# A change to a kernel

A Trainium2 kernel in raw Bass. Each change is traced through the code before it is run; then its result is given, and at the end why.

## The inputs

From the reference program:

~~~python
kernel_name = 'mk_cond_resid_d4_seqx_r8_a8b869'
~~~

The reference program's inputs, by name, type and shape:

~~~text
x: float32 [8, 128, 512]
itok_Bx16_0_63: int32 [8, 16]
itok_B_207_1644: int32 [8]
condB_coeff: float32 [8]
itok_B_2_6: int32 [8]
itok_B_3_7: int32 [8]
mask_Bx4096x4096_ik1: int32 [8, 512, 512]
L0_cond_Wq: float32 [4096, 512]
L0_cond_Wk: float32 [1024, 512]
L0_cond_Wv: float32 [1024, 512]
L0_cond_Wo: float32 [512, 4096]
L0_cond_q_norm_w: float32 [128]
L0_cond_k_norm_w: float32 [128]
L0_cond_k_cache: float32 [64, 32, 8, 128]
L0_cond_v_cache: float32 [64, 32, 8, 128]
L1_cond_W: float32 [512, 512]
L1_cond_b: float32 [512]
L2_cond_W_gate: float32 [1376, 512]
L2_cond_W_up: float32 [1376, 512]
L2_cond_W_down: float32 [512, 1376]
L2_cond_A_gate: float32 [1, 16, 16, 512]
L2_cond_B_gate: float32 [1, 16, 1376, 16]
L2_cond_A_up: float32 [1, 16, 16, 512]
L2_cond_B_up: float32 [1, 16, 1376, 16]
L2_cond_A_down: float32 [1, 16, 16, 1376]
L2_cond_B_down: float32 [1, 16, 512, 16]
L3_cond_weight: float32 [8, 512, 512]
~~~

## The kernel

This version passes the check below. Parts that the changes do not touch are left out, as marked.

~~~python
from contextlib import ExitStack
import numpy as np
import concourse.bass as bass
from concourse import mybir
F32 = mybir.dt.float32
F32R = mybir.dt.float32r
BF16 = mybir.dt.bfloat16
I32 = mybir.dt.int32
U32 = mybir.dt.uint32
ALU = mybir.AluOpType
ACT = mybir.ActivationFunctionType
P = 128
B, S, DM = 8, 128, 512
DC = DM // P
D = 128
HK, G = 8, 4
# ... lines 17 to 19 left out
KEYS = L + S
# ... lines 21 to 25 left out
F = 1376
FC = -(-F // P)
FR = F - (FC - 1) * P
NFREE = 512
FN = [(n, min(NFREE, F - n)) for n in range(0, F, NFREE)]
RANK = 16
# ... lines 32 to 39 left out
def three_pass(pe, out, l_hi, l_lo, r_hi, r_lo, first, last):
    pe.matmul(out, l_hi, r_hi, start=first, stop=False)
    pe.matmul(out, l_hi, r_lo, start=False, stop=False)
    return pe.matmul(out, l_lo, r_hi, start=False, stop=last)
def wait_apart(eng, sem, count, passed):
    eng.wait_ge(sem, count)
    if not isinstance(count, int):
        eng.sem_inc(passed, 1)
def make_identity(nc, pool, ident, step):
    pool.memset(ident, 0.0).then_inc(step, 1)
# ... lines 50 to 56 stand in the diff
        def sem(name):
            return ctx.enter_context(nc.semaphore(name))
        ps = ctx.enter_context(nc.psum_tensor("at_ps", [P, 8 * NFREE], F32))
        def bank(n, cols=NFREE):
            return ps[:, n * NFREE:n * NFREE + cols]
        SCORE_PARTS = [(0, KEYS // 2), (KEYS // 2, KEYS)]
        def slot(h):
            at = 2 * (h % 2) * NFREE + NFREE - SCORE_PARTS[1][0]
# ... lines 65 to 71 stand in the diff
        wkv_raw = sb("wkv_raw", [P, 2, DM])
        wo_raw = sb("wo_raw", [P, DC, G * D])
        wqT_hi = sb("wqT_hi", [P, DC, G * D], F32R)
# ... lines 75 to 77 left out
        woT_hi = sb("woT_hi", [P, G, DM], F32R)
        woT_lo = sb("woT_lo", [P, G, DM], F32R)
# ... lines 80 to 83 left out
        mask = sb("mask", [P, B, KEYS], BF16)
# ... lines 85 to 129 left out
        x_loaded = sem("x_loaded")
        small_loaded = sem("small_loaded")
        ident_step = sem("ident_step")
# ... lines 133 to 139 left out
        xT_hi_done = sem("xT_hi_done")
        xT_done = sem("xT_done")
# ... lines 142 to 184 left out
        oT_hi_done = sem("oT_hi_done")
        oT_done = sem("oT_done")
        y_in_psum = sem("y_in_psum")
# ... lines 188 to 194 stand in the diff
            return g * (B * per) + (b * per + k)
        def following(g, b):
            return (g, b + 1) if b + 1 < B else (g + 1, 0)
# ... lines 198 to 205 left out
        def _(sp):
            sp.dma_start(xres[:], x.rearrange("b s d -> s b d")).then_inc(x_loaded, 16)
            sp.dma_start(seq_i[:], seqlens.rearrange("(o b) -> o b", o=1).broadcast_to([P, B])).then_inc(small_loaded, 16)
            sp.dma_start(table_sb, block_table.rearrange("(o b) n -> o (b n)", o=1).broadcast_to([P, B * NPP])).then_inc(small_loaded, 16)
            sp.dma_start(qw_sb, qw.rearrange("(o d) -> o d", o=1).broadcast_to([P, D])).then_inc(small_loaded, 16)
            sp.dma_start(kw_sb, kw.rearrange("(o d) -> o d", o=1).broadcast_to([P, D])).then_inc(small_loaded, 16)
            sp.dma_start(invf_sb, inv_freq.rearrange("(o d) -> o d", o=1).broadcast_to([P, HALF])).then_inc(small_loaded, 16)
            def load_qkv(g):
                sp.dma_start(wq_raw[:], wq[bass.ds(g * (G * D), G * D), :].rearrange("(e p) d -> p e d", p=P)).then_inc(wqkv_loaded, 16)
                sp.dma_start(wkv_raw[:, 0, :], wk[bass.ds(g * D, D), :]).then_inc(wqkv_loaded, 16)
                sp.dma_start(wkv_raw[:, 1, :], wv[bass.ds(g * D, D), :]).then_inc(wqkv_loaded, 16)
            def load_wo(g):
                sp.dma_start(wo_raw[:], wo[:, bass.ds(g * (G * D), G * D)].rearrange("(n p) e -> p n e", p=P)).then_inc(wo_loaded, 16)
            load_qkv(0)
            load_wo(0)
            with sp.Fori(0, HK - 1) as g:
                sp.wait_ge(wqkv_in_psum, g * QKV_GROUPS + QKV_GROUPS)
# ... lines 223 to 232 stand in the diff
            pool.wait_ge(ident_step, 2)
            pool.iota(tok_i[:], pattern=[[0, 1]], base=0, channel_multiplier=1).then_inc(iota_done, 1)
            pool.iota(key_no_i, pattern=[[1, L]], base=0, channel_multiplier=0).then_inc(iota_done, 1)
# ... lines 236 to 238 left out
            pool.memset(mask[:, :, L:KEYS], 0.0).then_inc(iota_done, 1)
# ... lines 240 to 248 left out
            def next_head(g):
                wait_apart(pool, idx_ready, upto(g, B - 1, 1, 1), pool_passed)
                pool.tensor_scalar(head_no[:], head_no[:], 1.0, None, ALU.add).then_inc(head_step, 1)
            def start_gather(g, b):
                wait_apart(pool, head_step, g + 1, pool_passed)
                indices(b).then_inc(idx_ready, 1)
                wait_apart(pool, idx_ready, upto(g, b, 1, 1), pool_passed)
            def rotate_k(g, b):
                pool.wait_ge(k_turned, upto(g, b, 1, 1))
                pool.tensor_tensor(k_rot[:, 0:HALF], u_k[:, 0:HALF], w_k[:, HALF:D], ALU.subtract)
                pool.tensor_tensor(k_rot[:, HALF:D], u_k[:, HALF:D], w_k[:, 0:HALF], ALU.add).then_inc(k_rot_done, 1)
# ... lines 260 to 322 left out
        def _(act):
# ... lines 324 to 329 left out
            def hi(out, src, ready, count, done):
                act.wait_ge(ready, count)
                act.activation(out, src, ACT.Copy).then_inc(done, 1)
# ... lines 333 to 456 left out
            def lo(out, src, hi_part, hi_done, count, done):
                dve.wait_ge(hi_done, count)
                dve.tensor_tensor(out, src, hi_part.bitcast(F32), ALU.subtract).then_inc(done, 1)
# ... lines 460 to 571 left out
        def _(pe):
# ... lines 573 to 747 left out
                    times_v(g, b, 4)
            group(0, True, False)
            with pe.Fori(1, HK - 1) as g:
# ... lines 751 to 890 stand in the diff
        def sem(name):
            return ctx.enter_context(nc.semaphore("sw_" + name))
        ps = ctx.enter_context(nc.psum_tensor("sw_ps", [P, 8, NFREE], F32))
        ident = sb("ident", [P, P])
        gT_hi = sb("gT_hi", [P, DC, F], F32R)
        gT_lo = sb("gT_lo", [P, DC, F], F32R)
        uT_hi = sb("uT_hi", [P, DC, F], F32R)
        uT_lo = sb("uT_lo", [P, DC, F], F32R)
        dT_hi = sb("dT_hi", [P, FC, DM], F32R)
        dT_lo = sb("dT_lo", [P, FC, DM], F32R)
# ... lines 901 to 914 stand in the diff
            block = prep.enter_context(nc.Block())
# ... lines 916 to 944 stand in the diff
                for t in range(len(tiles)):
                    hi, _, src = place(t)
                    act.wait_ge(tile_in_psum, t + 1)
                    act.activation(hi, src, ACT.Copy).then_inc(tile_hi_done, 1)
            @block.vector
            def _(dve):
                for t in range(len(tiles)):
                    hi, lo, src = place(t)
                    dve.wait_ge(tile_hi_done, t + 1)
                    dve.tensor_tensor(lo, src, hi.bitcast(F32), ALU.subtract).then_inc(tile_done, 1)
# ... lines 955 to 972 stand in the diff
        tgu = sb("tgu", [R2, S], F32R)
        bguT = sb("bguT", [R2, F], F32R)
        T_LO = [slice(r, r + RANK) for r in (0, R2 // 2)]
        B_LO = [slice(r, r + RANK) for r in (2 * RANK, R2 // 2 + 2 * RANK)]
        adT = sb("adT", [P, FC, 2, RANK], F32R)
        td_hi = sb("td_hi", [2 * RANK, S], F32R)
        td_lo = sb("td_lo", [2 * RANK, S], F32R)
        bdT_hi = sb("bdT_hi", [2 * RANK, DM], F32R)
        bdT_lo = sb("bdT_lo", [2 * RANK, DM], F32R)
        w_raw = [sb(f"w_raw{j}", [P, DC, P]) for j in range(2)]
        wT_hi = sb("wT_hi", [P, DC, DM], F32R)
        wT_lo = sb("wT_lo", [P, DC, DM], F32R)
# ... lines 985 to 987 left out
        pool_passed = sem("pool_passed")
        sp_passed = sem("sp_passed")
        x_loaded = sem("x_loaded")
        lora_loaded = sem("lora_loaded")
        res_loaded = sem("res_loaded")
        w_loaded = [sem(f"w_loaded{j}") for j in range(2)]
        in_psum = sem("in_psum")
        hi_done = sem("hi_done")
        out_done = sem("out_done")
# ... lines 997 to 1000 left out
        pe_passed = sem("pe_passed")
        added = sem("added")
# ... lines 1003 to 1009 stand in the diff
        TURN = ADAPTER + FIRST
        LAST = ADAPTER + [ACT0, ACT1, ACT2, TD]
        TAIL = ADAPTER
        BANKS = [4, 5, 7]
        DOWN_BANK = 6
        def before(i, turn):
            if turn is AHEAD:
                return 0
            if turn is FIRST:
                return len(AHEAD)
            if turn is TAIL:
                return before(B - 1, LAST) + len(LAST)
            return (i - 1) * len(TURN) + (len(AHEAD) + len(FIRST))
        def number(i, step, turn):
            return before(i, turn) + turn.index(step)
        def step_bank(step, turn):
            first = 0 if turn is not AHEAD else 1
            return BANKS[(first + turn.index(step)) % 3]
        def leaving(step, turn):
            bk = ps[:, step_bank(step, turn), :]
            flat = lambda t: t.rearrange("p c s -> p (c s)")
            def whole(src, hi, lo, scale=1.0):
                return src, hi, scale, [(src, hi, lo)]
            if step in (ACT0, ACT1, ACT2):
                n = [ACT0, ACT1, ACT2].index(step)
                cs = slice(4 * n, min(4 * n + 4, FC))
# ... lines 1036 to 1045 left out
            if step in (BGU0, BGU1, BGU2):
                n, k = FN[[BGU0, BGU1, BGU2].index(step)]
                at = slice(n, n + k)
# ... lines 1049 to 1058 left out
        def _(sp):
            def load_next(i):
                sp.dma_start(x_next[:], x[bass.ds(i, 1)].rearrange("o s d -> (o s) d")).then_inc(x_loaded, 16)
                r = sp.value_load(lora_idx.rearrange("(o b) -> o b", o=1)[:, bass.ds(i, 1)], min_val=0, max_val=15)
                for m, (a, b_) in enumerate(((a_gate, b_gate), (a_up, b_up))):
                    for n in range(REPS - 1):
                        at = (m * REPS + n) * RANK
# ... lines 1066 to 1104 left out
        def _(pool):
# ... lines 1106 to 1108 left out
            pool.memset(act_t[:, F:FPAD], 0.0).then_inc(zeroed, 1)
            def repeat_ranks(loaded):
                wait_apart(pool, lora_loaded, loaded * 192 + 192, pool_passed)
                for m in range(2):
                    pool.tensor_copy(bgu_rep[:, :, m, :, :], bgu_raw[:, :, m, :].unsqueeze(2).broadcast_to([P, FC, REPS, RANK])).then_inc(repeated, 1)
                pool.tensor_copy(bd_rep[:], bd_raw[:].unsqueeze(2).broadcast_to([P, DC, 2, RANK])).then_inc(repeated, 1)
# ... lines 1115 to 1117 left out
            with pool.Fori(1, B - 1) as i:
                wait_apart(pool, in_psum, before(i, TURN), pool_passed)
                repeat_ranks(i + 1)
        @block.scalar
        def _(act):
            def hi(i, steps, turn):
                for step in steps:
                    if step in turn:
                        src, out_hi, scale, _ = leaving(step, turn)
                        act.wait_ge(in_psum, number(i, step, turn) + 1)
                        act.activation(out_hi, src, ACT.Copy, scale=scale).then_inc(hi_done, 1)
            def silu_of(i, n):
                at, k = FN[n]
                act.wait_ge(gu_in_psum, i * len(FN) + n + 1)
                act.activation(act_t[:, at:at + k], ps[:, 2 * (n % 2), 0:k], ACT.Silu).then_inc(silu_done, 1)
            def batch(i, turn):
                silu_of(i, 0)
                hi(i, (W0, W1, Z), turn)
# ... lines 1136 to 1142 stand in the diff
                batch(i, TURN)
            batch(B - 1, LAST)
            hi(B, TAIL, TAIL)
        @block.vector
        def _(dve):
            def lo(i, steps, turn):
                for step in steps:
                    if step in turn:
                        _, _, scale, parts = leaving(step, turn)
                        dve.wait_ge(hi_done, number(i, step, turn) + 1)
                        for src, h, out_lo in parts:
                            ins = dve.scalar_tensor_tensor(out=out_lo, in0=src, scalar=scale, in1=h.bitcast(F32), op0=ALU.mult, op1=ALU.subtract)
                        ins.then_inc(out_done, 1)
            def times_up(i, n):
                at, k = FN[n]
                dve.wait_ge(silu_done, i * len(FN) + n + 1)
                dve.tensor_tensor(act_t[:, at:at + k], ps[:, 2 * (n % 2) + 1, 0:k], act_t[:, at:at + k], ALU.mult).then_inc(act_done, 1)
            def finish(i):
                dve.wait_ge(product_done, i + 1)
                dve.tensor_tensor(x_res[:], ps[:, DOWN_BANK, :], x_res[:], ALU.add).then_inc(result_done, 1)
            def batch(i, turn):
                times_up(i, 0)
                lo(i, (W0, W1, Z), turn)
                times_up(i, 1)
                lo(i, (W2, W3, ACT0), turn)
                times_up(i, 2)
# ... lines 1169 to 1175 stand in the diff
                lo(i, (BD,), turn)
            dve.wait_ge(zeroed, 4)
            lo(0, AHEAD, AHEAD)
            batch(0, FIRST)
            with dve.Fori(1, B - 1) as i:
                batch(i, TURN)
            batch(B - 1, LAST)
# ... lines 1183 to 1185 left out
        def _(pe):
            def parts_done(i, step, turn):
                pe.wait_ge(out_done, number(i, step, turn) + 1)
            def free_bank(i, step, turn):
                k = turn.index(step)
                if turn is not AHEAD or k >= 3:
                    wait_apart(pe, out_done, number(i, step, turn) - (2 if k >= 2 else 1), pe_passed)
            def act_transposed(i, step, turn):
                n = [ACT0, ACT1, ACT2].index(step)
                pe.wait_ge(act_done, i * len(FN) + n + 1)
# ... lines 1196 to 1200 left out
            def next_transposed(i, step, turn, loaded):
                if step == X:
                    pe.wait_ge(x_loaded, loaded * 16 + 16)
                if step == AGU:
                    pe.wait_ge(lora_loaded, loaded * 192 + 192)
                if step in (BGU0, BD):
                    pe.wait_ge(repeated, loaded * 3 + 3)
                free_bank(i, step, turn)
                bk = ps[:, step_bank(step, turn), :]
                if step == X:
                    for c in range(DC):
                        ins = pe.transpose(bk[:, c * S:(c + 1) * S], x_next[:, c * P:(c + 1) * P], ident[:])
                elif step == AGU:
                    for c in range(DC):
                        ins = pe.transpose(bk[:, c * R2:(c + 1) * R2], agu_raw[:, c * P:(c + 1) * P], ident[0:R2, 0:R2])
                elif step in (BGU0, BGU1, BGU2):
                    n, k = FN[[BGU0, BGU1, BGU2].index(step)]
                    for at in range(n, n + k, P):
                        rows = min(P, F - at)
                        src = bgu_rep[0:rows, at // P].rearrange("p m t r -> p (m t r)")
                        ins = pe.transpose(bk[:, at - n:at - n + rows], src, ident[0:rows, 0:rows])
                elif step == AD:
                    for c in range(FC):
                        ins = pe.transpose(bk[:, c * RANK:(c + 1) * RANK], ad_raw[:, c * P:(c + 1) * P], ident[0:RANK, 0:RANK])
                else:
                    for c in range(DC):
                        src = bd_rep[:, c].rearrange("p t r -> p (t r)")
                        ins = pe.transpose(bk[0:2 * RANK, c * P:(c + 1) * P], src, ident[:])
                ins.then_inc(in_psum, 1)
            def adapter_transposed(i, step, turn):
# ... lines 1231 to 1237 left out
                for n in range(DC):
                    src = x_res[:, n * P:(n + 1) * P] if step == Z else w_raw[c % 2][:, n, :]
                    ins = pe.transpose(bk[:, n * P:(n + 1) * P], src, ident[:])
                ins.then_inc(in_psum, 1)
            def adapter_product(i, turn):
# ... lines 1243 to 1246 left out
                ins.then_inc(product_done, 1)
            def into_ranks(i, turn):
                parts_done(i, AGU, turn)
                free_bank(i, TGU, turn)
                for c in range(DC):
                    ins = three_pass(pe, ps[:, step_bank(TGU, turn), 0:S], aguT_hi[:, c, :], aguT_lo[:, c, :],
                                     xT_hi[:, c, :], xT_lo[:, c, :], c == 0, c == DC - 1)
                ins.then_inc(in_psum, 1)
            def gate_up(i, n):
                at, k = FN[n]
                cols = slice(at, at + k)
                if n == 2:
                    pe.wait_ge(act_done, i * len(FN) + 1)
                for m, (wh, wl) in enumerate(((gT_hi, gT_lo), (uT_hi, uT_lo))):
                    bk = ps[:, 2 * (n % 2) + m, 0:k]
                    for c in range(DC):
                        three_pass(pe, bk, xT_hi[:, c, :], xT_lo[:, c, :], wh[:, c, cols], wl[:, c, cols], c == 0, False)
# ... lines 1264 to 1269 stand in the diff
                    for step in (W0, W1, Z):
                        adapter_transposed(i, step, turn)
                gate_up(i, 1)
                if turn is not FIRST:
                    for step in (W2, W3):
                        adapter_transposed(i, step, turn)
                act_transposed(i, ACT0, turn)
                gate_up(i, 2)
# ... lines 1278 to 1291 stand in the diff
                    rows = P if c < FC - 1 else FR
                    ranks = adT[0:rows, c, :, :].rearrange("p t r -> p (t r)")
                    at = ps[0:2 * RANK, step_bank(TD, turn), 0:S]
# ... lines 1295 to 1312 stand in the diff
                else:
                    next_transposed(0, step, AHEAD, 0)
# ... lines 1315 to 1327 stand in the diff
        "L2_cond_A_gate", "L2_cond_B_gate", "L2_cond_A_up", "L2_cond_B_up", "L2_cond_A_down", "L2_cond_B_down",
        "L3_cond_weight"]
def kernel(**inputs):
# ... lines 1331 to 1334 left out
    for name in _INS:
        a = np.ascontiguousarray(inputs[name])
        arrays[f"in_{name}"] = a
        t[name] = nc.dram_tensor(f"in_{name}", a.shape, mybir.dt.from_np(a.dtype), kind="ExternalInput").ap()
# ... lines 1339 to 1351 stand in the diff
~~~

## The check

Each version is built for the chip and then run in the instruction-level simulator with its race detector on. The run must end, and the outputs must be finite and agree with the reference within bounds. A version can fail by a data race, a semaphore race, a deadlock, NaN or inf, wrong values, a read of memory that it has not written, or a refusal by the build. The simulator fills memory that was never written with NaN and refuses most reads of bytes that still belong to an earlier tile.

## Change 1, to the kernel above

~~~diff
--- before.py
+++ after.py
@@ -50,7 +50,7 @@
     pool.wait_ge(step, 1)
     pool.affine_select(out=ident, in_=ident, compare_op=ALU.not_equal, fill=1.0, base=0,
                        pattern=[[-1, P]], channel_multiplier=1).then_inc(step, 1)
-def attention(nc, x, block_table, seqlens, wq, wk, wv, wo, qw, kw, k_cache, v_cache, inv_freq, x_out):
+def attention(nc, x, block_table, seqlens, wq, wk, wv, wo, qw, kw, k_cache, v_cache, inv_freq, xres):
     with ExitStack() as ctx:
         def sb(name, shape, dt=F32):
             return ctx.enter_context(nc.sbuf_tensor("at_" + name, shape, dt))
@@ -65,7 +65,6 @@
             return ps[:, at:at + KEYS]
         Q_BANK, KV_BANK, A_BANK, B_BANK, O_BANK = 4, 5, 6, 7, 3
         ident = sb("ident", [P, P])
-        xres = sb("xres", [P, B, DM])
         xT_hi = sb("xT_hi", [P, DC, B * S], F32R)
         xT_lo = sb("xT_lo", [P, DC, B * S], F32R)
         wq_raw = sb("wq_raw", [P, G, DM])
@@ -188,7 +187,6 @@
         y_bank_free = sem("y_bank_free")
         pool_passed = sem("pool_passed")
         dve_passed = sem("dve_passed")
-        stored = sem("stored")
         QKV_GROUPS, WO_GROUPS = DC + DC // 2, G
         WEIGHT_BANKS = [A_BANK, B_BANK]
         def upto(g, b, per, k=0):
@@ -223,10 +221,6 @@
                 sp.wait_ge(wo_in_psum, g * WO_GROUPS + WO_GROUPS)
                 load_qkv(g + 1)
                 load_wo(g + 1)
-            for b in range(B):
-                sp.wait_ge(y_bank_free, 1 + upto(HK - 1, b, 1, 1))
-                sp.dma_start(x_out[b], xres[:, b, :]).then_inc(stored, 16)
-            sp.wait_ge(stored, 16 * B)
         @block.gpsimd
         def _(pool):
             make_identity(nc, pool, ident[:], ident_step)
@@ -751,140 +745,209 @@
                 group(g, False, False)
             group(HK - 1, False, True)
             output(HK, 0, range(G))
-def dense_signed(nc, x, w, bias, coeff, mask, x_out):
+def dense_signed(nc, xres, w, bias, coeff, mask, x_out):
     with ExitStack() as ctx:
         def sb(name, shape, dt=F32):
             return ctx.enter_context(nc.sbuf_tensor("ds_" + name, shape, dt))
         def sem(name):
-            return ctx.enter_context(nc.semaphore(name))
+            return ctx.enter_context(nc.semaphore("ds_" + name))
         ps = ctx.enter_context(nc.psum_tensor("ds_ps", [P, 8, NFREE], F32))
-        X_BANK, OUT_BANK, W_BANK = 0, 2, 4
+        X_BANK, DENSE_BANK, SIGN_BANK, W_BANK = 0, 2, 4, 4
         ident = sb("ident", [P, P])
         w_raw = sb("w_raw", [P, DC, DM])
-        wT = sb("wT", [P, DC, DM])
+        wT_hi = sb("wT_hi", [P, DC, DM], F32R)
+        wT_lo = sb("wT_lo", [P, DC, DM], F32R)
         bias_sb = sb("bias_sb", [P, DM])
         coeff_sb = sb("coeff_sb", [P, B])
-        coeff2 = sb("coeff2", [P, B])
-        neg_coeff = sb("neg_coeff", [P, B])
-        x_raw = [sb(f"x_raw{j}", [P, DM]) for j in range(2)]
-        x_bias = [sb(f"x_bias{j}", [P, DM]) for j in range(2)]
+        zero = sb("zero", [P, DM])
+        x_copy = sb("x_copy", [P, B, DM])
+        x_sum = sb("x_sum", [P, B])
+        sign_bias = sb("sign_bias", [P, B])
         mask_raw = [sb(f"mask_raw{j}", [P, DC, DM], I32) for j in range(2)]
         xT_hi = [sb(f"xT_hi{j}", [P, DC, S], F32R) for j in range(2)]
         xT_lo = [sb(f"xT_lo{j}", [P, DC, S], F32R) for j in range(2)]
-        both = [sb(f"both{j}", [P, DC, DM]) for j in range(2)]
+        x_in = [sb(f"x_in{j}", [P, DM]) for j in range(2)]
+        x_bias = [sb(f"x_bias{j}", [P, DM]) for j in range(2)]
+        signed = [sb(f"signed{j}", [P, DM]) for j in range(2)]
         m_hi = [sb(f"m_hi{j}", [P, DC, DM], F32R) for j in range(2)]
         m_lo = [sb(f"m_lo{j}", [P, DC, DM], F32R) for j in range(2)]
-        result = sb("result", [P, B, DM])
-        ident_step = sem("ds_ident_step")
-        w_loaded = sem("ds_w_loaded")
-        small_loaded = sem("ds_small_loaded")
-        x_loaded = [sem(f"ds_x_loaded{j}") for j in range(2)]
-        mask_loaded = [sem(f"ds_mask_loaded{j}") for j in range(2)]
-        w_in_psum = sem("ds_w_in_psum")
-        wT_done = sem("ds_wT_done")
-        coeff_ready = sem("ds_coeff_ready")
-        x_in_psum = sem("ds_x_in_psum")
-        xT_hi_done = sem("ds_xT_hi_done")
-        xT_done = sem("ds_xT_done")
-        x_bias_done = sem("ds_x_bias_done")
-        both_done = sem("ds_both_done")
-        m_hi_done = sem("ds_m_hi_done")
-        m_done = sem("ds_m_done")
-        product_done = sem("ds_product_done")
-        added = sem("ds_added")
-        stored = sem("ds_stored")
+        ident_step = sem("ident_step")
+        w_loaded = sem("w_loaded")
+        small_loaded = sem("small_loaded")
+        mask_loaded = [sem(f"mask_loaded{j}") for j in range(2)]
+        w_in_psum = sem("w_in_psum")
+        wT_hi_done = sem("wT_hi_done")
+        wT_done = sem("wT_done")
+        sums_done = sem("sums_done")
+        sign_bias_done = sem("sign_bias_done")
+        x_copied = sem("x_copied")
+        x_in_psum = sem("x_in_psum")
+        xT_hi_done = sem("xT_hi_done")
+        xT_done = sem("xT_done")
+        x_bias_done = sem("x_bias_done")
+        m_hi_done = sem("m_hi_done")
+        m_done = sem("m_done")
+        pool_passed = sem("pool_passed")
+        dense_done = sem("dense_done")
+        sign_done = sem("sign_done")
+        signed_done = sem("signed_done")
+        dense_added = sem("dense_added")
+        added = sem("added")
+        stored = sem("stored")
         PAIRS = B // 2
         block = ctx.enter_context(nc.Block())
         @block.sync
         def _(sp):
+            def load_mask(i, j):
+                sp.dma_start(mask_raw[j][:], mask[bass.ds(i, 1)].rearrange("o (c p) n -> p (o c) n", p=P)).then_inc(mask_loaded[j], 16)
             sp.dma_start(w_raw[:], w.rearrange("(c p) i -> p c i", p=P)).then_inc(w_loaded, 16)
             sp.dma_start(bias_sb[:], bias.rearrange("(o d) -> o d", o=1).broadcast_to([P, DM])).then_inc(small_loaded, 16)
             sp.dma_start(coeff_sb[:], coeff.rearrange("(o b) -> o b", o=1).broadcast_to([P, B])).then_inc(small_loaded, 16)
-            def load_x(i, j):
-                sp.dma_start(x_raw[j][:], x[bass.ds(i, 1)].rearrange("o s d -> (o s) d")).then_inc(x_loaded[j], 16)
-            def load_mask(i, j):
-                sp.dma_start(mask_raw[j][:], mask[bass.ds(i, 1)].rearrange("o (c p) n -> p (o c) n", p=P)).then_inc(mask_loaded[j], 16)
             for j in range(2):
-                load_x(j, j)
                 load_mask(j, j)
             with sp.Fori(0, PAIRS - 1) as p:
                 for j in range(2):
-                    sp.wait_ge(both_done, p * 2 + j + 1)
+                    sp.wait_ge(m_done, p * 2 + j + 1)
                     load_mask(p * 2 + j + 2, j)
-                    sp.wait_ge(added, p * 2 + j + 1)
-                    load_x(p * 2 + j + 2, j)
             for i in range(B):
                 sp.wait_ge(added, i + 1)
-                sp.dma_start(x_out[i], result[:, i, :]).then_inc(stored, 16)
+                sp.dma_start(x_out[i], xres[:, i, :]).then_inc(stored, 16)
             sp.wait_ge(stored, 16 * B)
         @block.gpsimd
         def _(pool):
             make_identity(nc, pool, ident[:], ident_step)
+            pool.memset(zero[:], 0.0).then_inc(ident_step, 1)
+            pool.wait_ge(ident_step, 3)
             pool.wait_ge(small_loaded, 32)
-            pool.tensor_scalar(coeff2[:], coeff_sb[:], 2.0, None, ALU.mult).then_inc(coeff_ready, 1)
-            pool.tensor_scalar(neg_coeff[:], coeff_sb[:], -1.0, None, ALU.mult).then_inc(coeff_ready, 1)
-            with pool.Fori(0, PAIRS) as p:
+            def copy_in(p, j):
+                if not isinstance(p, int):
+                    wait_apart(pool, x_in_psum, p * 2 + j - 1, pool_passed)
+                pool.tensor_tensor(x_in[j][:], xres[:, bass.ds(p * 2 + j, 1), :].rearrange("p o d -> p (o d)"), zero[:], ALU.add).then_inc(x_copied, 1)
+            def add_bias(p, j):
+                if not isinstance(p, int):
+                    wait_apart(pool, added, p * 2 + j - 1, pool_passed)
+                pool.tensor_tensor(x_bias[j][:], xres[:, bass.ds(p * 2 + j, 1), :].rearrange("p o d -> p (o d)"), bias_sb[:], ALU.add).then_inc(x_bias_done, 1)
+            def add_up(p, j):
+                pool.wait_ge(signed_done, p * 2 + j + 1)
+                wait_apart(pool, dense_added, p * 2 + j + 1, pool_passed)
+                pool.tensor_tensor(xres[:, bass.ds(p * 2 + j, 1), :].rearrange("p o d -> p (o d)"), x_bias[j][:], signed[j][:], ALU.add).then_inc(added, 1)
+            for j in range(2):
+                copy_in(0, j)
+                add_bias(0, j)
+            pool.wait_ge(sums_done, B)
+            with pool.Fori(1, PAIRS) as p:
                 for j in range(2):
-                    pool.wait_ge(x_loaded[j], p * 16 + 16)
-                    pool.tensor_tensor(x_bias[j][:], x_raw[j][:], bias_sb[:], ALU.add).then_inc(x_bias_done, 1)
+                    copy_in(p, j)
+                    add_up(p - 1, j)
+                    add_bias(p, j)
+            for j in range(2):
+                add_up(PAIRS - 1, j)
         @block.scalar
         def _(act):
+            for i in range(B):
+                act.activation(x_copy[:, i, :], xres[:, i, :], ACT.Copy, accum_out=x_sum[:, i:i + 1]).then_inc(sums_done, 1)
+            def x_and_mask(p, j):
+                act.wait_ge(x_in_psum, p * 2 + j + 1)
+                act.activation(xT_hi[j][:].rearrange("p c s -> p (c s)"), ps[:, X_BANK + j, :], ACT.Copy).then_inc(xT_hi_done, 1)
+            def mask_hi(p, j, first=True):
+                act.wait_ge(mask_loaded[j], p * 16 + 16)
+                if not first:
+                    act.wait_ge(sign_done, p * 2 + j - 1)
+                act.activation(m_hi[j][:], mask_raw[j][:], ACT.Copy, scale=2.0).then_inc(m_hi_done, 1)
+            def times_coeff(p, j):
+                at = bass.ds(p * 2 + j, 1)
+                act.wait_ge(sign_done, p * 2 + j + 1)
+                if not isinstance(p, int) or p > 0:
+                    act.wait_ge(added, p * 2 + j - 1)
+                act.activation(signed[j][:], ps[:, SIGN_BANK + j, :], ACT.Identity, scale=coeff_sb[:, at], bias=sign_bias[:, at]).then_inc(signed_done, 1)
             for c in range(DC):
                 act.wait_ge(w_in_psum, c + 1)
-                act.activation(wT[:, c, :], ps[:, W_BANK + c, :], ACT.Copy).then_inc(wT_done, 1)
-            with act.Fori(0, PAIRS) as p:
+                act.activation(wT_hi[:, c, :], ps[:, W_BANK + c, :], ACT.Copy).then_inc(wT_hi_done, 1)
+            for j in range(2):
+                x_and_mask(0, j)
+            for j in range(2):
+                mask_hi(0, j)
+            act.wait_ge(sign_bias_done, 1)
+            def turn(p):
                 for j in range(2):
-                    act.wait_ge(x_in_psum, p * 2 + j + 1)
-                    act.activation(xT_hi[j][:].rearrange("p c s -> p (c s)"), ps[:, X_BANK + j, :], ACT.Copy).then_inc(xT_hi_done, 1)
-                    act.wait_ge(both_done, p * 2 + j + 1)
-                    act.activation(m_hi[j][:], both[j][:], ACT.Identity, bias=neg_coeff[:, bass.ds(p * 2 + j, 1)]).then_inc(m_hi_done, 1)
+                    x_and_mask(p + 1, j)
+                    mask_hi(p + 1, j, first=False)
+                    times_coeff(p, j)
+            turn(0)
+            with act.Fori(1, PAIRS - 1) as p:
+                turn(p)
+            for j in range(2):
+                times_coeff(PAIRS - 1, j)
         @block.vector
         def _(dve):
-            dve.wait_ge(coeff_ready, 2)
-            dve.wait_ge(wT_done, DC)
-            with dve.Fori(0, PAIRS) as p:
+            flat = lambda t: t.rearrange("p c n -> p (c n)")
+            for c in range(DC):
+                dve.wait_ge(wT_hi_done, c + 1)
+                dve.tensor_tensor(wT_lo[:, c, :], ps[:, W_BANK + c, :], wT_hi[:, c, :].bitcast(F32), ALU.subtract).then_inc(wT_done, 1)
+            dve.wait_ge(small_loaded, 32)
+            dve.wait_ge(sums_done, B)
+            dve.scalar_tensor_tensor(out=sign_bias[:], in0=x_sum[:], scalar=-1.0, in1=coeff_sb[:], op0=ALU.mult, op1=ALU.mult).then_inc(sign_bias_done, 1)
+            def x_lo(p, j):
+                dve.wait_ge(xT_hi_done, p * 2 + j + 1)
+                dve.tensor_tensor(flat(xT_lo[j][:]), ps[:, X_BANK + j, :], flat(xT_hi[j][:]).bitcast(F32), ALU.subtract).then_inc(xT_done, 1)
+            def mask_lo(p, j):
+                dve.wait_ge(m_hi_done, p * 2 + j + 1)
+                dve.scalar_tensor_tensor(out=flat(m_lo[j][:]), in0=flat(mask_raw[j][:]), scalar=2.0, in1=flat(m_hi[j][:]).bitcast(F32),
+                                         op0=ALU.mult, op1=ALU.subtract).then_inc(m_done, 1)
+            def add_dense(p, j):
+                dve.wait_ge(dense_done, p * 2 + j + 1)
+                dve.wait_ge(x_bias_done, p * 2 + j + 1)
+                dve.tensor_tensor(x_bias[j][:], ps[:, DENSE_BANK + j, :], x_bias[j][:], ALU.add).then_inc(dense_added, 1)
+            for j in range(2):
+                x_lo(0, j)
+            for j in range(2):
+                mask_lo(0, j)
+            with dve.Fori(0, PAIRS - 1) as p:
                 for j in range(2):
-                    at = bass.ds(p * 2 + j, 1)
-                    dve.wait_ge(mask_loaded[j], p * 16 + 16)
-                    dve.scalar_tensor_tensor(out=both[j][:].rearrange("p c n -> p (c n)"), in0=mask_raw[j][:].rearrange("p c n -> p (c n)"),
-                                             scalar=coeff2[:, at], in1=wT[:].rearrange("p c n -> p (c n)"),
-                                             op0=ALU.mult, op1=ALU.add).then_inc(both_done, 1)
-                for j in range(2):
-                    at = bass.ds(p * 2 + j, 1)
-                    dve.wait_ge(xT_hi_done, p * 2 + j + 1)
-                    dve.tensor_tensor(xT_lo[j][:].rearrange("p c s -> p (c s)"), ps[:, X_BANK + j, :],
-                                      xT_hi[j][:].rearrange("p c s -> p (c s)").bitcast(F32), ALU.subtract).then_inc(xT_done, 1)
-                    dve.wait_ge(m_hi_done, p * 2 + j + 1)
-                    dve.scalar_tensor_tensor(out=m_lo[j][:].rearrange("p c n -> p (c n)"), in0=both[j][:].rearrange("p c n -> p (c n)"),
-                                             scalar=neg_coeff[:, at], in1=m_hi[j][:].rearrange("p c n -> p (c n)").bitcast(F32),
-                                             op0=ALU.add, op1=ALU.subtract).then_inc(m_done, 1)
-                for j in range(2):
-                    dve.wait_ge(product_done, p * 2 + j + 1)
-                    dve.wait_ge(x_bias_done, p * 2 + j + 1)
-                    dve.tensor_tensor(result[:, bass.ds(p * 2 + j, 1), :].rearrange("p o d -> p (o d)"), ps[:, OUT_BANK + j, :],
-                                      x_bias[j][:], ALU.add).then_inc(added, 1)
+                    add_dense(p, j)
+                    x_lo(p + 1, j)
+                    mask_lo(p + 1, j)
+            for j in range(2):
+                add_dense(PAIRS - 1, j)
         @block.tensor
         def _(pe):
+            def tokens(p, j):
+                pe.wait_ge(x_copied, p * 2 + j + 1)
+                for c in range(DC):
+                    ins = pe.transpose(ps[:, X_BANK + j, c * S:(c + 1) * S], x_in[j][:, c * P:(c + 1) * P], ident[:])
+                ins.then_inc(x_in_psum, 1)
+            def product(bank, j, hi, lo):
+                for c in range(DC):
+                    ins = three_pass(pe, ps[:, bank + j, :], xT_hi[j][:, c, :], xT_lo[j][:, c, :], hi[:, c, :], lo[:, c, :], c == 0, c == DC - 1)
+                return ins
+            def batch(p, j):
+                pe.wait_ge(xT_done, p * 2 + j + 1)
+                if not isinstance(p, int):
+                    pe.wait_ge(dense_added, p * 2 + j - 1)
+                    pe.wait_ge(signed_done, p * 2 + j - 1)
+                product(DENSE_BANK, j, wT_hi, wT_lo).then_inc(dense_done, 1)
+                pe.wait_ge(m_done, p * 2 + j + 1)
+                product(SIGN_BANK, j, m_hi[j], m_lo[j]).then_inc(sign_done, 1)
             pe.wait_ge(ident_step, 2)
+            for j in range(2):
+                tokens(0, j)
             pe.wait_ge(w_loaded, 16)
             for c in range(DC):
                 for o in range(DC):
                     ins = pe.transpose(ps[:, W_BANK + c, o * P:(o + 1) * P], w_raw[:, o, c * P:(c + 1) * P], ident[:])
                 ins.then_inc(w_in_psum, 1)
-            with pe.Fori(0, PAIRS) as p:
+            pe.wait_ge(wT_done, DC)
+            batch(0, 0)
+            tokens(1, 0)
+            batch(0, 1)
+            tokens(1, 1)
+            with pe.Fori(1, PAIRS - 1) as p:
                 for j in range(2):
-                    pe.wait_ge(x_loaded[j], p * 16 + 16)
-                    for c in range(DC):
-                        ins = pe.transpose(ps[:, X_BANK + j, c * S:(c + 1) * S], x_raw[j][:, c * P:(c + 1) * P], ident[:])
-                    ins.then_inc(x_in_psum, 1)
-                for j in range(2):
-                    pe.wait_ge(xT_done, p * 2 + j + 1)
-                    pe.wait_ge(m_done, p * 2 + j + 1)
-                    for c in range(DC):
-                        ins = three_pass(pe, ps[:, OUT_BANK + j, :], xT_hi[j][:, c, :], xT_lo[j][:, c, :],
-                                         m_hi[j][:, c, :], m_lo[j][:, c, :], c == 0, c == DC - 1)
-                    ins.then_inc(product_done, 1)
-def swiglu_adapters(nc, x, w_gate, w_up, w_down, a_gate, b_gate, a_up, b_up, a_down, b_down, lora_idx, weight, ids, out):
+                    batch(p, j)
+                    tokens(p + 1, j)
+            for j in range(2):
+                batch((PAIRS - 1), j)
+def swiglu_adapters(nc, x, w_gate, w_up, w_down, a_gate, b_gate, a_up, b_up, a_down, b_down, lora_idx, weight, ids, out, free):
     with ExitStack() as ctx:
         def sb(name, shape, dt=F32):
             return ctx.enter_context(nc.sbuf_tensor("sw_" + name, shape, dt))
@@ -901,14 +964,17 @@
         ident_step = sem("ident_step")
         with ExitStack() as prep:
             raws = [prep.enter_context(nc.sbuf_tensor(f"sw_raw{m}", [P, FC, DM], F32)) for m in range(2)]
-            down_raw = raws[0][:].rearrange("p c d -> p (c d)")[:, 0:DC * F].rearrange("p (c f) -> p c f", c=DC)
-            raw_loaded = [sem(f"raw_loaded{m}") for m in range(3)]
+            raw_loaded = [sem(f"raw_loaded{n}") for n in range(3 * len(FN))]
             tile_in_psum = sem("tile_in_psum")
             tile_hi_done = sem("tile_hi_done")
             tile_done = sem("tile_done")
-            tiles = [(m, c, n, k) for m in range(2) for c in range(DC) for n, k in FN] + [(2, c, 0, DM) for c in range(FC)]
+            tiles = [(m, c, n, k, m * len(FN) + g) for m in range(2) for g, (n, k) in enumerate(FN) for c in range(DC)]
+            tiles += [(2, c, 0, DM, 2 * len(FN) + c // 4) for c in range(FC)]
+            def down_piece(g):
+                n, k = FN[g]
+                return raws[0][:].rearrange("p c d -> p (c d)")[:, DC * n:DC * (n + k)].rearrange("p (c f) -> p c f", c=DC)
             def place(t):
-                m, c, n, k = tiles[t]
+                m, c, n, k, _ = tiles[t]
                 rows = P if m < 2 or c < FC - 1 else FR
                 hi, lo = ((gT_hi, gT_lo), (uT_hi, uT_lo), (dT_hi, dT_lo))[m]
                 return hi[0:rows, c, n:n + k], lo[0:rows, c, n:n + k], ps[0:rows, t % 8, 0:k]
@@ -916,29 +982,33 @@
             @block.sync
             def _(sp):
                 for m, w in enumerate((w_gate, w_up)):
-                    sp.dma_start(raws[m][:, 0:FC - 1, :], w[0:(FC - 1) * P].rearrange("(c p) d -> p c d", p=P)).then_inc(raw_loaded[m], 16)
-                    sp.dma_start(raws[m][0:FR, FC - 1, :], w[(FC - 1) * P:F]).then_inc(raw_loaded[m], 16)
+                    for g, (n, k) in enumerate(FN):
+                        done, full = raw_loaded[m * len(FN) + g], k // P
+                        sp.dma_start(raws[m][:, n // P:n // P + full, :], w[n:n + full * P].rearrange("(c p) d -> p c d", p=P)).then_inc(done, 16)
+                        if k % P:
+                            sp.dma_start(raws[m][0:k % P, n // P + full, :], w[n + full * P:n + k]).then_inc(done, 16)
                 sp.wait_ge(tile_in_psum, DC * len(FN))
-                sp.dma_start(down_raw, w_down.rearrange("(c p) f -> p c f", p=P)).then_inc(raw_loaded[2], 16)
+                for g, (n, k) in enumerate(FN):
+                    sp.dma_start(down_piece(g), w_down.rearrange("(c p) f -> p c f", p=P)[:, :, n:n + k]).then_inc(raw_loaded[2 * len(FN) + g], 16)
             @block.gpsimd
             def _(pool):
                 make_identity(nc, pool, ident[:], ident_step)
             @block.tensor
             def _(pe):
                 pe.wait_ge(ident_step, 2)
-                for t, (m, c, n, k) in enumerate(tiles):
-                    if t % (DC * len(FN)) == 0:
-                        pe.wait_ge(raw_loaded[m], 32 if m < 2 else 16) if t <= 2 * DC * len(FN) else None
+                for t, (m, c, n, k, piece) in enumerate(tiles):
+                    if c % DC == 0:
+                        pe.wait_ge(raw_loaded[piece], 32 if m < 2 and k % P else 16)
                     if t >= 8:
                         pe.wait_ge(tile_done, t - 7)
+                    rows = P if m < 2 or c < FC - 1 else FR
                     for at in range(n, n + k, P):
                         cols = min(P, n + k - at)
                         if m < 2:
                             src = raws[m][0:cols, at // P, c * P:(c + 1) * P]
-                            ins = pe.transpose(ps[:, t % 8, at - n:at - n + cols], src, ident[0:cols, 0:cols])
                         else:
-                            rows = P if c < FC - 1 else FR
-                            ins = pe.transpose(ps[0:rows, t % 8, at:at + P], down_raw[:, at // P, c * P:c * P + rows], ident[:])
+                            src = down_piece(c // 4)[:, at // P, (c % 4) * P:(c % 4) * P + rows]
+                        ins = pe.transpose(ps[0:rows, t % 8, at - n:at - n + cols], src, ident[0:cols, 0:cols])
                     ins.then_inc(tile_in_psum, 1)
             @block.scalar
             def _(act):
@@ -955,18 +1025,25 @@
         FPAD = FC * P
         REPS = 4
         R2 = 2 * REPS * RANK
-        x_next = sb("x_next", [P, DM])
-        x_res = sb("x_res", [P, DM])
+        carved = [0]
+        def carve(shape):
+            size = int(np.prod(shape))
+            flat = free[:].rearrange("p c d -> p (c d)")[:, carved[0]:carved[0] + size]
+            carved[0] += size
+            names = "abcd"[:len(shape)]
+            return flat.rearrange(f"p ({' '.join(names)}) -> p {' '.join(names)}", **dict(zip(names, shape)))
+        x_next = carve([DM])
+        x_res = carve([DM])
         xT_hi = sb("xT_hi", [P, DC, S], F32R)
         xT_lo = sb("xT_lo", [P, DC, S], F32R)
-        act_t = sb("act_t", [P, FPAD])
+        act_t = carve([FPAD])
         actT_hi = sb("actT_hi", [P, FC, S], F32R)
         actT_lo = sb("actT_lo", [P, FC, S], F32R)
         agu_raw = sb("agu_raw", [R2, DM])
         bgu_raw = sb("bgu_raw", [P, FC, 2, RANK])
         ad_raw = sb("ad_raw", [RANK, FPAD])
         bd_raw = sb("bd_raw", [P, DC, RANK])
-        bgu_rep = sb("bgu_rep", [P, FC, 2, REPS, RANK])
+        bgu_rep = carve([FC, 2, REPS, RANK])
         bd_rep = sb("bd_rep", [P, DC, 2, RANK])
         aguT_hi = sb("aguT_hi", [P, DC, R2], F32R)
         aguT_lo = sb("aguT_lo", [P, DC, R2], F32R)
@@ -1003,7 +1080,7 @@
         product_done = sem("product_done")
         result_done = sem("result_done")
         stored = sem("stored")
-        W0, W1, Z, W2, W3, ACT0, ACT1, X, AGU, BGU0, ACT2, BGU1, BGU2, TGU, TD, AD, BD = range(17)
+        W0, W1, Z, W2, W3, ACT0, ACT1, X, ACT2, AGU, BGU0, BGU1, TD, BGU2, TGU, AD, BD = range(17)
         ADAPTER = [W0, W1, Z, W2, W3]
         AHEAD = [X, AGU, BGU0, BGU1, BGU2, TGU, AD, BD]
         FIRST = list(range(ACT0, BD + 1))
@@ -1136,7 +1213,7 @@
                 silu_of(i, 1)
                 hi(i, (W2, W3, ACT0), turn)
                 silu_of(i, 2)
-                hi(i, (ACT1, X, AGU, BGU0, ACT2, BGU1, BGU2, TGU, TD, AD, BD), turn)
+                hi(i, (ACT1, X, ACT2, AGU, BGU0, BGU1, TD, BGU2, TGU, AD, BD), turn)
             hi(0, AHEAD, AHEAD)
             batch(0, FIRST)
             with act.Fori(1, B - 1) as i:
@@ -1169,7 +1246,7 @@
                 lo(i, (ACT1,), turn)
                 if turn is not FIRST:
                     finish(i - 1)
-                lo(i, (X, AGU, BGU0, ACT2, BGU1, BGU2, TGU, TD, AD), turn)
+                lo(i, (X, ACT2, AGU, BGU0, BGU1, TD, BGU2, TGU, AD), turn)
                 dve.wait_ge(down_in_psum, i + 1)
                 dve.wait_ge(res_loaded, i * 16 + 16)
                 dve.tensor_tensor(x_res[:], ps[:, DOWN_BANK, :], x_res[:], ALU.add).then_inc(added, 1)
@@ -1264,6 +1341,15 @@
                     r = slice(m * (R2 // 2), (m + 1) * (R2 // 2))
                     ins = pe.matmul(bk, tgu[r, :], bguT[r, cols], start=False, stop=True)
                 ins.then_inc(gu_in_psum, 1)
+            def down(cs):
+                for c in cs:
+                    rows = P if c < FC - 1 else FR
+                    three_pass(pe, ps[:, DOWN_BANK, :], actT_hi[0:rows, c, :], actT_lo[0:rows, c, :],
+                               dT_hi[0:rows, c, :], dT_lo[0:rows, c, :], c == 0, False)
+            def follow(i, steps, turn):
+                if turn is not LAST:
+                    for step in steps:
+                        next_transposed(i, step, turn, i + 1)
             def batch(i, turn):
                 gate_up(i, 0)
                 if turn is not FIRST:
@@ -1278,14 +1364,16 @@
                 act_transposed(i, ACT1, turn)
                 if turn is not FIRST:
                     adapter_product(i, turn)
-                if turn is not LAST:
-                    for step in (X, AGU, BGU0):
-                        next_transposed(i, step, turn, i + 1)
+                follow(i, (X,), turn)
                 act_transposed(i, ACT2, turn)
-                if turn is not LAST:
-                    for step in (BGU1, BGU2):
-                        next_transposed(i, step, turn, i + 1)
-                    into_ranks(i, turn)
+                follow(i, (AGU,), turn)
+                if turn is not FIRST:
+                    pe.wait_ge(result_done, i)
+                down(range(0, 4))
+                follow(i, (BGU0,), turn)
+                parts_done(i, ACT1, turn)
+                down(range(4, 8))
+                follow(i, (BGU1,), turn)
                 parts_done(i, ACT2, turn)
                 free_bank(i, TD, turn)
                 for c in range(FC):
@@ -1295,18 +1383,14 @@
                     pe.matmul(at, ranks, actT_hi[0:rows, c, :], start=c == 0, stop=False)
                     ins = pe.matmul(at, ranks, actT_lo[0:rows, c, :], start=False, stop=c == FC - 1)
                 ins.then_inc(in_psum, 1)
-                if turn is not FIRST:
-                    pe.wait_ge(result_done, i)
-                for c in range(FC):
-                    rows = P if c < FC - 1 else FR
-                    three_pass(pe, ps[:, DOWN_BANK, :], actT_hi[0:rows, c, :], actT_lo[0:rows, c, :],
-                               dT_hi[0:rows, c, :], dT_lo[0:rows, c, :], c == 0, False)
+                follow(i, (BGU2,), turn)
+                down(range(8, FC))
                 if turn is not LAST:
-                    next_transposed(i, AD, turn, i + 1)
+                    into_ranks(i, turn)
+                follow(i, (AD,), turn)
                 parts_done(i, TD, turn)
                 three_pass(pe, ps[:, DOWN_BANK, :], td_hi[:], td_lo[:], bdT_hi[:], bdT_lo[:], False, True).then_inc(down_in_psum, 1)
-                if turn is not LAST:
-                    next_transposed(i, BD, turn, i + 1)
+                follow(i, (BD,), turn)
             for step in AHEAD:
                 if step == TGU:
                     into_ranks(0, AHEAD)
@@ -1315,13 +1399,22 @@
             pe.wait_ge(out_done, len(AHEAD))
             batch(0, FIRST)
             with pe.Fori(1, B - 1) as i:
-                pe.wait_ge(out_done, before(i, TURN))
+                pe.wait_ge(out_done, before(i, TURN) - 2)
                 batch(i, TURN)
-            pe.wait_ge(out_done, before(B - 1, LAST))
+            pe.wait_ge(out_done, before(B - 1, LAST) - 2)
             batch(B - 1, LAST)
             for step in TAIL:
                 adapter_transposed(B, step, TAIL)
             adapter_product(B, TAIL)
+def stages(nc, t, inv_freq, x_mid, out):
+    with ExitStack() as ctx:
+        xres = ctx.enter_context(nc.sbuf_tensor("xres", [P, B, DM], F32))
+        attention(nc, t["x"], t["itok_Bx16_0_63"], t["itok_B_207_1644"], t["L0_cond_Wq"], t["L0_cond_Wk"], t["L0_cond_Wv"],
+                  t["L0_cond_Wo"], t["L0_cond_q_norm_w"], t["L0_cond_k_norm_w"], t["L0_cond_k_cache"], t["L0_cond_v_cache"],
+                  inv_freq, xres)
+        dense_signed(nc, xres, t["L1_cond_W"], t["L1_cond_b"], t["condB_coeff"], t["mask_Bx4096x4096_ik1"], x_mid)
+        swiglu_adapters(nc, x_mid, *[t[f"L2_cond_{n}"] for n in ("W_gate", "W_up", "W_down", "A_gate", "B_gate", "A_up", "B_up", "A_down", "B_down")],
+                        t["itok_B_2_6"], t["L3_cond_weight"], t["itok_B_3_7"], out, xres)
 _INS = ["x", "itok_Bx16_0_63", "itok_B_207_1644", "condB_coeff", "itok_B_2_6", "itok_B_3_7", "mask_Bx4096x4096_ik1",
         "L0_cond_Wq", "L0_cond_Wk", "L0_cond_Wv", "L0_cond_Wo", "L0_cond_q_norm_w", "L0_cond_k_norm_w",
         "L0_cond_k_cache", "L0_cond_v_cache", "L1_cond_W", "L1_cond_b", "L2_cond_W_gate", "L2_cond_W_up", "L2_cond_W_down",
@@ -1339,13 +1432,8 @@
     inv = (1.0 / np.power(np.float32(THETA), np.arange(0, D, 2, dtype=np.float32) / np.float32(D))).astype(np.float32)
     arrays["inv_freq"] = inv
     inv_freq = nc.dram_tensor("inv_freq", inv.shape, F32, kind="ExternalInput").ap()
-    stage = [nc.dram_tensor(f"x_stage{n}", (B, S, DM), F32).ap() for n in range(2)]
+    x_mid = nc.dram_tensor("x_mid", (B, S, DM), F32).ap()
     out = nc.dram_tensor("out", (B, S, DM), F32, kind="ExternalOutput").ap()
-    attention(nc, t["x"], t["itok_Bx16_0_63"], t["itok_B_207_1644"], t["L0_cond_Wq"], t["L0_cond_Wk"], t["L0_cond_Wv"],
-              t["L0_cond_Wo"], t["L0_cond_q_norm_w"], t["L0_cond_k_norm_w"], t["L0_cond_k_cache"], t["L0_cond_v_cache"],
-              inv_freq, stage[0])
-    dense_signed(nc, stage[0], t["L1_cond_W"], t["L1_cond_b"], t["condB_coeff"], t["mask_Bx4096x4096_ik1"], stage[1])
-    swiglu_adapters(nc, stage[1], *[t[f"L2_cond_{n}"] for n in ("W_gate", "W_up", "W_down", "A_gate", "B_gate", "A_up", "B_up", "A_down", "B_down")],
-                    t["itok_B_2_6"], t["L3_cond_weight"], t["itok_B_3_7"], out)
+    stages(nc, t, inv_freq, x_mid, out)
     r = run_bass_kernel_spmd(nc, [arrays], core_ids=[0])
     return r.results[0]["out"]
~~~

### Trace

**Step 1. The hunks.**
- `attention`: takes `xres`; its own `at_xres`, the `stored` semaphore and the `x_out` stores go.
- `dense_signed`: rewritten. `wT_hi/lo`, `zero`, `x_copy`, `x_sum`, `sign_bias`, `x_in`, `signed` are new. Banks are X 0-1, DENSE 2-3, SIGN 4-5, W 4-7. There are many new semaphores.
- swiglu preparation: nine `raw_loaded` semaphores; `down_piece` lies in `raws[0]`.
- swiglu buffers: `x_next`, `x_res`, `act_t`, `bgu_rep` are carved from `free`.
- Step order of the 17 steps, and the ACT, DVE and PE sequences; `down` split in three; entry waits lowered by 2.
- `stages` allocates `xres`; one staging tensor remains.

**Step 2. Does the handoff of `xres` lose a wait?** The removed lines waited on `y_bank_free` only to store. The stage works in its own `nc.Block()`, and `dense_signed` opens another. The preparation block of swiglu hands `gT_hi` over by the same block end. The attention writers of `xres` other than its load are left out. No printed line opposes the handoff.

**Step 3. Carving.** 512 + 512 + 1408 + 11·2·4·16 = 1408 gives 3840 elements of the 4096 in `free`. The stores from `xres` finish at `sp.wait_ge(stored, 16 * B)`, before the block ends. Bytes per partition in the main phase of swiglu: weights 88064 + 45056, ident 512, `xres` 16384, which is 150016. The rest: xT 4096, actT 11264, agu 2048, bgu_raw 1408, ad_raw 5632, bd_raw 256, bd_rep 512, aguT 4096, tgu 512, bguT 5504, adT 1408, td 1024, bdT 4096, w_raw 4096, wT 16384, together 62336. The sum is 212352 against about 208 KiB. Lines 985 to 987 are left out and may allocate more, so only a few hundred bytes remain for them. Growth over the old version is 16384 − 15360 = 1024. This is a small open risk.

**Step 4. Preparation.** `FN` is (0,512), (512,512), (1024,352). The last piece has full = 2 and 96 rows over, hence two DMAs and the wait for 32. Down pieces are single DMAs and wait for 16. `sp.wait_ge(tile_in_psum, DC * len(FN))` is 12, the whole of m = 0, before `raws[0]` is overwritten. Closed.

**Step 5. Dense prologue.** PE does tokens(0,0), tokens(0,1), then W transposes into banks 4-7. `pe.wait_ge(wT_done, DC)` follows the readers of all four, so SIGN banks 4-5 are free. ACT reads `xres` for the sums; Pool's first write to `xres` follows `pool.wait_ge(sums_done, B)`. DVE also waits for that before `sign_bias`. The value is coeff·(2·x·mask) − coeff·sum(x), a valid rewriting of a ±1 mask.

**Step 6. Middle trips, j = 0, p = 1.** Pool copy_in(1,0) waits `x_in_psum` ≥ 1, so x_in[0] has been read. add_up(0,0) needs signed_done 1 and dense_added 1. ACT turn(0): x_and_mask(1,0) waits x_in_psum 3, which PE reaches after batch(0,0). mask_hi(1,0) needs sign_done 1 and the mask reload, which SP issues after m_done 1. times_coeff(0,0) then gives signed_done 1. There is no cycle. xT_hi[0] is rewritten only behind tokens(1,0), after the matmuls of batch(0,0), and matmuls complete in program order.

**Step 7. PSUM reuse in `batch`.** The guards are
`if not isinstance(p, int): pe.wait_ge(dense_added, p * 2 + j - 1)` and `pe.wait_ge(signed_done, p * 2 + j - 1)`.
PAIRS is 4. p = 0 is an int and needs none. p = 1, 2 come from `pe.Fori(1, PAIRS - 1)` and wait for 1, 2, 3, 4. The last pair is `batch((PAIRS - 1), j)`, p = 3, a Python int, so both waits vanish. They would have been 5 and 6. Does another wait cover them?

**Step 8. batch(3,0).** Just before it, tokens(3,1) waits x_copied ≥ 8. Pool issues copy_in(3,1) after add_up(2,0), which waited signed_done ≥ 5 and dense_added ≥ 5. So banks 2 and 4 have been read. This one is covered indirectly.

**Step 9. batch(3,1), dense bank 3.** `pe.wait_ge(xT_done, 8)` comes from x_lo(3,1), issued on DVE after add_dense(2,1). The Trainium skill's VectorE page describes DVE as a strict FIFO queue whose next op starts after the pipe empties, so this read is behind in engine order, and not by dense_added itself.

**Step 10. batch(3,1), sign bank 5.** The last reader is times_coeff(2,1) on ACT:
`act.activation(signed[j][:], ps[:, SIGN_BANK + j, :], ...).then_inc(signed_done, 1)`, giving signed_done 6. In turn(2), ACT's order is x_and_mask(3,1), mask_hi(3,1), times_coeff(2,1). PE's waits for batch(3,1) are xT_done 8 and m_done 8. Those need xT_hi_done 8 and m_hi_done 8, both incremented before times_coeff(2,1). The Pool path covers only signed_done 5: the add_up(2,1) that waits for 6 follows copy_in(3,1), and PE waits on nothing later from Pool. DVE never waits on signed_done. So no chain leads from the bank 5 read of batch 5 to the `product(SIGN_BANK, 1, ...)` write of batch 7.

**Step 11. Does timing hide it?** PE does the dense product first, which gives ACT slack, but nothing orders the two. The Trainium skill's PSUM page says that a ScalarE read and a TensorE write on the same bank and quadrant collide and need a semaphore guard. A detector of unordered accesses reports the pair whatever the slack.

**Step 12. Swiglu order.** A TURN is 17 steps and PE emits them in the list's order. Entering with before − 2 leaves only AD and BD open; TGU, index 14, is done before gate_up. The first down part in LAST needs ACT0: `pe.wait_ge(result_done, i)` comes from finish, behind lo(ACT1) on DVE. `parts_done(i, ACT1, turn)` and ACT2 guard the others. AD rewrites adT only after the TD matmuls. Step 0 of the next turn uses the bank of index 15 and waits number − 1. Closed.

**Step 13. Weighing.** The missing order on PSUM bank 5 holds on every schedule and comes in the second stage, before swiglu runs. The space total is the only thing that could come first, and it appears to fit. The forecast is a data race between PE's last sign product and ACT's times_coeff(2,1).

Verdict before the run: it fails with a data race (chance of passing: 7 in 100).

### Result

The version failed with a data race.

~~~text
PsumBankConflict: PSUM bank conflict (core 0): PE WRITE(ds_ps) and the earlier Activation READ(ds_ps) both use PSUM bank 5, partitions 0-31, and nothing orders them: the earlier instruction is Activation instruction #1404 and engine PE is only synchronized with Activation instructions through #1403.
Prior Instruction I-7716 : ACT Activation out=[dt.float32@ds_signed1_set:[[512, 128], [1, 512]]] in=[dt.float32@ds_ps_set+2560:[[4096, 128], [1, 512]], dt.float32@ds_sign_bias_set:R[Activation_tmp_7712][[8, 128], [1, 1]], dt.float32@ds_coeff_sb_set:R[Activation_tmp_7714][[8, 128], [1, 1]], 0] func=ActivationFunctionType.Identity  update:S[ds_signed_done]++1
Current Instruction I-8009 :  PE Matmult wait:S[ds_m_done]>=8 out=[dt.float32@ds_ps_set+2560:[[4096, 128], [1, 512]]] in=[dt.float32r@ds_m_hi1_set:[[2048, 128], [1, 512]], dt.float32r@ds_xT_hi1_set:[[512, 128], [1, 128]]] start_tensor_calc=True stop_tensor_calc=False tile_size=(128, 128) tile_position=(0, 0) 
~~~

## Trying a fix

Step 10 found it. Activation #1404, the bank 5 read, is times_coeff(2, 1), which raises `signed_done` to 6. The PE Matmult waiting for `ds_m_done` >= 8 opens the sign product of batch(3, 1), whose Python int `p` drops the guard. Admitting nonzero ints restores both counts.

~~~diff
--- before.py
+++ after.py
@@ -923,5 +923,5 @@
             def batch(p, j):
                 pe.wait_ge(xT_done, p * 2 + j + 1)
-                if not isinstance(p, int):
+                if not isinstance(p, int) or p > 0:
                     pe.wait_ge(dense_added, p * 2 + j - 1)
                     pe.wait_ge(signed_done, p * 2 + j - 1)
~~~

The last pair now waits for 5 and 6 on `dense_added` and `signed_done`. add_dense(2, j) and times_coeff(2, j) raise these and need only products of batch(2, j) and earlier work, so no cycle arises. Later increments follow the counted ones on their engine. The other int tests in the dense stage run only with 0 or a loop value. The remaining risk is swiglu, which had not run: its reordered steps recount well, but left-out waits could disagree. Chance of passing: 84 in 100.

The patched version passed the check.

The run confirms that the restored guard ends the conflict and that swiglu passes; the patched version was not run on a chip. The patch cures the fault. Only the wait for `signed_done` 6 adds order, giving up overlap between PE's last products and that ACT read.

Two forecast claims are false. "need only products of batch(2, j) and earlier work": ACT issues `times_coeff(2, 1)` behind `x_and_mask(3, 1)`, which needs tokens(3, 1); PE issues those before batch(3, 0), so no cycle arises. "run only with 0 or a loop value": `times_coeff(PAIRS - 1, j)` passes 3, and its test already has `or p > 0`.

## Why change 1 failed

The deciding rule is on the Trainium skill's PSUM page and in the message: a ScalarE read and a TensorE write on one bank and quadrant need an ordering.

Before the change the product bank had it through SP, which reloaded `x_raw[j]` only behind `added`, the increment of the DVE read of that bank.

On a chip nothing orders the pair either: an overlap raises `PSUM_COLLISION`, and a late read would take the new product.

The trace in hindsight. The forecast was right, by the right cause. Steps 7 and 10 decided it.

Step 9 closes dense bank 3 on DVE queue order, "behind in engine order, and not by dense_added itself". The order holds, and in the patched version the restored wait also names it. Its source is misnamed: "strict FIFO" stands on the TensorE and PSUM pages, and the VectorE page adds that a next op that is not held starts before the pipe empties.

Step 2 rested on left-out attention lines and step 3 on left-out allocations; the patched version has the same lines, so its pass settles both doubts for the check.

To carry over. When a software-pipelined loop peels its last trip and guards its waits with `isinstance(p, int)`, evaluate the guard for the peeled tail as well as for trip 0. Then check, for each PSUM bank or buffer that the tail rewrites, that a remaining chain of waits reaches the last reader on another engine.
